# Layer 0 layer norm spread through the pair items; layer 1 projection, transpose and attention-input pipeline deepened by one stage

A Trainium2 kernel in raw Bass, reviewed for correctness before it was run.

## The reference

~~~python
import numpy as np
import jax
import jax.numpy as jnp
def _softmax(x, axis=-1):
    return jax.nn.softmax(x, axis=axis)
def _gelu(x):
    return jax.nn.gelu(x, approximate=True)
def _silu(x):
    return jax.nn.silu(x)
def _sigmoid(x):
    return jax.nn.sigmoid(x)
def _layernorm(x, axis=-1, eps=1e-5):
    m = jnp.mean(x, axis=axis, keepdims=True)
    v = jnp.var(x, axis=axis, keepdims=True)
    return (x - m) / jnp.sqrt(v + eps)
def _scatter_add(tgt, idx, src, axis=0):
    return tgt.at[idx].add(src)
def _segment_sum(src, seg, n):
    return jax.ops.segment_sum(src, seg, n)
kernel_name = 'mk_adj_preln_d2_adj_128_79e8d4'
def setup_inputs(seed: int = 0):
    np.random.seed(seed)
    _w = jnp.asarray
    def _rec_inputs():
        import jax
        import jax.numpy as jnp
        _gk = jax.random.key(seed)
        x = -0.0005207 + 1.001 * jax.random.normal(jax.random.fold_in(_gk, 1), (8192, 128), jnp.float32)
        _w = (1.0 + jnp.arange(8192, dtype=jnp.float32)) ** -0.5
        _w = _w / _w.mean()
        _pij = jnp.clip(0.00390625 * _w[:, None] * _w[None, :], 0.0, 1.0)
        _a = jax.random.uniform(jax.random.fold_in(_gk, 2), (8192, 8192)) < _pij
        _a = jnp.logical_or(_a, jnp.eye(8192, dtype=bool))
        _af = _a.astype(jnp.float32)
        _af = _af * jax.random.uniform(jax.random.fold_in(_gk, 3), (8192, 8192), jnp.float32, 0.05, 1)
        adj = _af
        return x, adj
    x, adj = _rec_inputs()
    def _L0_gnn_setup():
        import jax, jax.numpy as jnp
        import numpy as np
        N = 16384
        IN_DIM = 128
        OUT_DIM = 128
        def _message(X, A, W):
            deg = jnp.sum(A, axis=1, keepdims=True)
            A_norm = A / jnp.where(deg > 0, deg, 1.0)
            return A_norm @ X @ W
        key = jax.random.key(seed)
        k1, k2, k3, k4 = jax.random.split(key, 4)
        X = jax.random.normal(k1, (N, IN_DIM), dtype=jnp.float32)
        A = jax.random.uniform(k2, (N, N), dtype=jnp.float32)
        W_in = jax.random.normal(k3, (IN_DIM, OUT_DIM), dtype=jnp.float32) / np.sqrt(IN_DIM)
        W_out = jax.random.normal(k4, (IN_DIM, OUT_DIM), dtype=jnp.float32) / np.sqrt(IN_DIM)
        return {'X': X, 'A': A, 'W_in': W_in, 'W_out': W_out}
    _L0_gnn_all = _L0_gnn_setup()
    _L0_gnn_in = {k: v for k, v in _L0_gnn_all.items() if k in ('W_in', 'W_out', )}
    del _L0_gnn_all
    def _L1_gnn_setup():
        import jax, jax.numpy as jnp
        import numpy as np
        NEG = -9000000000000000.0
        ALPHA = 0.2
        key = jax.random.key(seed)
        k1, k2, k3, k4, k5 = jax.random.split(key, 5)
        N, F_in, F_out = (8192, 128, 128)
        x = jax.random.normal(k1, (N, F_in), dtype=jnp.float32)
        adj = jax.random.randint(k2, (N, N), 0, 2).astype(jnp.float32)
        W = jax.random.normal(k3, (F_in, F_out), dtype=jnp.float32) * (1.0 / np.sqrt(F_in))
        a1 = jax.random.normal(k4, (F_out,), dtype=jnp.float32) * (1.0 / np.sqrt(2 * F_out))
        a2 = jax.random.normal(k5, (F_out,), dtype=jnp.float32) * (1.0 / np.sqrt(2 * F_out))
        a_bias = jnp.zeros((1,), dtype=jnp.float32)
        return {'x': x, 'adj': adj, 'W': W, 'a1': a1, 'a2': a2, 'a_bias': a_bias}
    _L1_gnn_all = _L1_gnn_setup()
    _L1_gnn_in = {k: v for k, v in _L1_gnn_all.items() if k in ('W', 'a1', 'a2', 'a_bias', )}
    del _L1_gnn_all
    return {
        "x": x,
        "adj": adj,
        "L0_gnn_W_in": _L0_gnn_in["W_in"],
        "L0_gnn_W_out": _L0_gnn_in["W_out"],
        "L1_gnn_W": _L1_gnn_in["W"],
        "L1_gnn_a1": _L1_gnn_in["a1"],
        "L1_gnn_a2": _L1_gnn_in["a2"],
        "L1_gnn_a_bias": _L1_gnn_in["a_bias"],
    }
def reference(x, adj, L0_gnn_W_in, L0_gnn_W_out, L1_gnn_W, L1_gnn_a1, L1_gnn_a2, L1_gnn_a_bias):
    import jax
    import jax.numpy as jnp
    def _L0_gnn_ref(X, A, W_in, W_out):
        import jax, jax.numpy as jnp
        import numpy as np
        N = 16384
        IN_DIM = 128
        OUT_DIM = 128
        def _message(X, A, W):
            deg = jnp.sum(A, axis=1, keepdims=True)
            A_norm = A / jnp.where(deg > 0, deg, 1.0)
            return A_norm @ X @ W
        X_in = _message(X, A, W_in)
        X_out = _message(X, A.T, W_out)
        return X_in + X_out
    def _L1_gnn_ref(x, adj, W, a1, a2, a_bias):
        import jax, jax.numpy as jnp
        import numpy as np
        NEG = -9000000000000000.0
        ALPHA = 0.2
        h = x @ W
        s1 = h @ a1
        s2 = h @ a2
        e = jax.nn.leaky_relu(s1[:, None] + s2[None, :] + a_bias[0], negative_slope=ALPHA)
        e = jnp.where(adj > 0, e, NEG)
        attention = jax.nn.softmax(e, axis=1)
        return attention @ h
    h = jnp.maximum(_layernorm(x, axis=-1), 0.0)
    x = x + _L0_gnn_ref(h, adj, L0_gnn_W_in, L0_gnn_W_out)
    h = jnp.maximum(_layernorm(x, axis=-1), 0.0)
    x = x + _L1_gnn_ref(h, adj, L1_gnn_W, L1_gnn_a1, L1_gnn_a2, L1_gnn_a_bias)
    return x
_drawn_inputs = setup_inputs
def setup_inputs(seed=0):
    import zlib
    import numpy as np
    out = dict(_drawn_inputs(seed))
    spreads = {}
    factors = {}
    for name, (base, spread) in spreads.items():
        noise = np.random.default_rng([zlib.crc32(name.encode()), seed]).standard_normal(out[name].shape)
        drawn = base * np.exp(spread * noise) if base else spread * noise
        out[name] = jnp.asarray(drawn.astype(out[name].dtype))
    for name, factor in factors.items():
        out[name] = (out[name] * factor).astype(out[name].dtype)
    return out
~~~

## The kernel before

This version passed the check below.

Parts that the change does not touch are left out, as marked.

~~~python
from contextlib import ExitStack
import concourse.bass as bass
from concourse import mybir
F32 = mybir.dt.float32
F32R = mybir.dt.float32r
U8 = mybir.dt.uint8
ALU = mybir.AluOpType
ACT = mybir.ActivationFunctionType
AX_X = mybir.AxisListType.X
P = 128
EPS = 1e-5
SLOPE = 0.2
CAP = float(2.0 ** 90)
def graph_layers(nc, x, adj, w_in, w_out, w_att, a1, a2, a_bias, out):
    N, D = x.shape
    assert D == P
    NT = N // P
    IT = 4
    ROWS = IT * P
    IB = N // ROWS
    JT = 8
    COLS = JT * P
    CB = N // COLS
    STEPS = CB * IB
    SUB = JT // 2
    LNT = 8
    assert SUB == IT and CB * LNT == NT and IB == 2 * CB
    x_rows = x.rearrange("(c t p) d -> c p t d", p=P, t=LNT)
    adj_v = adj.rearrange("(b t p) (c w) -> b c p t w", t=IT, p=P, w=COLS)
    mask_dram = nc.dram_tensor("mask_scratch", (IB, P, NT, ROWS), U8, kind="Internal").ap()
    out_rows = out.rearrange("(b t p) d -> b p t d", t=IT, p=P)
    with ExitStack() as whole:
        def keep(name, shape, dt=F32):
            return whole.enter_context(nc.sbuf_tensor(name, shape, dt))
        in_sum = keep("in_sum", [P, N])
        out_sum = keep("out_sum", [P, N])
        row_parts = keep("row_parts", [P, NT, CB])
        col_parts = keep("col_parts", [P, NT, IB])
        ident = keep("ident", [P, P])
        eps = keep("eps", [P, 1])
        stats = keep("stats", [P, 2, LNT, 6])
        moments = keep("moments", [P, 2, LNT, 2])
        std = keep("std", [P, 2, LNT])
        rstd0 = keep("rstd0", [P, 2, LNT])
        newton = keep("newton", [P, 2, LNT])
        rstd = keep("rstd", [P, 2, LNT])
        shift = keep("shift", [P, 2, LNT])
        waits_done = whole.enter_context(nc.semaphore("waits_done"))
        def wait_alone(eng, sem, value):
            eng.wait_ge(sem, value)
            eng.sem_inc(waits_done, 1)
        STATS_CHAIN, FACTORS_CHAIN = 1, 5
        def norm_stats(dve, T, q, row_tile, chain, before, stats_ready):
            for t in range(T):
                ins = dve.bn_stats(stats[:, q, t, :], row_tile(t))
            ins.then_inc(chain, 1)
            wait_alone(dve, chain, before + 1)
            for t in range(T):
                ins = dve.bn_aggr(moments[:, q, t, :], stats[:, q, t, :])
            ins.then_inc(stats_ready, 1)
        def norm_factors(dve, T, q, chain, before, factors_ready):
            r0, nt, r = rstd0[:, q, 0:T], newton[:, q, 0:T], rstd[:, q, 0:T]
            dve.reciprocal(r0, std[:, q, 0:T]).then_inc(chain, 1)
            dve.wait_ge(chain, before + 1)
            dve.tensor_tensor(nt, r0, r0, ALU.mult).then_inc(chain, 1)
            dve.wait_ge(chain, before + 2)
            dve.scalar_tensor_tensor(out=nt, in0=moments[:, q, 0:T, 1], scalar=EPS,
                                     in1=nt, op0=ALU.add, op1=ALU.mult).then_inc(chain, 1)
            dve.wait_ge(chain, before + 3)
            dve.tensor_scalar(nt, nt, -0.5, 1.5, ALU.mult, ALU.add).then_inc(chain, 1)
            dve.wait_ge(chain, before + 4)
            dve.tensor_tensor(r, r0, nt, ALU.mult).then_inc(chain, 1)
            dve.wait_ge(chain, before + 5)
            dve.scalar_tensor_tensor(out=shift[:, q, 0:T], in0=moments[:, q, 0:T, 0], scalar=-1.0,
                                     in1=r, op0=ALU.mult, op1=ALU.mult).then_inc(factors_ready, 1)
        with ExitStack() as ctx:
            def sb(name, shape, dt=F32):
                return ctx.enter_context(nc.sbuf_tensor(name, shape, dt))
            def sem(name):
                return ctx.enter_context(nc.semaphore(name))
            h0 = sb("h0", [P, N])
            a_tile = sb("a_tile", [P, 2, IT, COLS])
            lie_hi = sb("lie_hi", [P, 2, COLS], F32R)
            lie_lo = sb("lie_lo", [P, 2, COLS], F32R)
            turn_hi = sb("turn_hi", [P, 2, 2, ROWS], F32R)
            turn_lo = sb("turn_lo", [P, 2, 2, ROWS], F32R)
            mask = sb("mask", [P, 2, JT, ROWS], U8)
            rowh_hi = sb("rowh_hi", [P, 2, ROWS], F32R)
            rowh_lo = sb("rowh_lo", [P, 2, ROWS], F32R)
            colh_hi = sb("colh_hi", [P, COLS], F32R)
            colh_lo = sb("colh_lo", [P, COLS], F32R)
            turned = ctx.enter_context(nc.psum_tensor("turned", [P, 2, 2, ROWS], F32))
            acc_in = ctx.enter_context(nc.psum_tensor("acc_in", [P, 2, ROWS], F32))
            acc_out = ctx.enter_context(nc.psum_tensor("acc_out", [P, 2, COLS // 2], F32))
            TURN_SLOTS = LIE_SLOTS = ACC_SLOTS = 2
            LIE_CREDIT = 2 * SUB
            MASK_CREDIT = 16
            ORDER = [(True, 0), (True, 1), (False, 0), (False, 1), (True, 2), (False, 2), (True, 3), (False, 3)]
            x_loaded = [sem(f"x_loaded{c}") for c in range(CB)]
            a_loaded = [sem(f"a_loaded{i}") for i in range(2)]
            mask_stored = [sem(f"mask_stored{i}") for i in range(2)]
            ident_zero = sem("ident_zero")
            ident_ready = sem("ident_ready")
            eps_ready = sem("eps_ready")
            sum_cleared = sem("sum_cleared")
            ln_chain = sem("ln_chain")
            stats_ready = sem("stats_ready")
            sqrt_done = sem("sqrt_done")
            factors_ready = sem("factors_ready")
            h0_ready = sem("h0_ready")
            rowh_hi_done = sem("rowh_hi_done")
            rowh_ready = sem("rowh_ready")
            colh_hi_done = sem("colh_hi_done")
            colh_ready = sem("colh_ready")
            turned_done = sem("turned_done")
            turn_hi_done = sem("turn_hi_done")
# ... lines 117 to 126 left out
            def _(sp):
# ... lines 128 to 134 left out
                load(1, 0, 1)
                with sp.Fori(1, STEPS // 2) as g:
                    for par in range(2):
                        n = 2 * g + par
# ... lines 139 to 142 left out
                for par in range(2):
                    store_mask(STEPS - 2 + par, IB - 2 + par, CB - 1, par)
                for par in range(2):
                    sp.wait_ge(mask_stored[par], MASK_CREDIT + 16 * (STEPS // 2))
            @block.tensor
            def _(pe):
                def turn(n, u, par):
# ... lines 150 to 155 left out
                    ins.then_inc(turned_done, 1)
                def lying_product(n, u, par, first):
                    pe.wait_ge(lie_ready, SUB * n + u + 1)
                    hi, lo = (h[:, par, bass.ts(u, P)] for h in (rowh_hi, rowh_lo))
                    s = u % 2
                    for i, (h, a) in enumerate(((hi, lie_hi), (hi, lie_lo), (lo, lie_hi))):
                        for half in range(2):
                            ins = pe.matmul(acc_out[:, half, :], h, a[:, s, bass.ts(half, COLS // 2)],
                                            start=(first and u == 0 and i == 0), stop=(i == 2),
                                            skip_group_check=True)
                    ins.then_inc(lie_used, 1)
                def turned_product(n, u, par, c):
# ... lines 168 to 170 left out
                    for k in range(2):
                        hi, lo = (h[:, bass.ts(2 * u + k, P)] for h in (colh_hi, colh_lo))
                        for i, (h, a) in enumerate(((hi, turn_hi), (hi, turn_lo), (lo, turn_hi))):
                            ins = pe.matmul(acc_in[:, par, :], h, a[:, s, k, :],
                                            start=(u == 0 and k == 0 and i == 0),
                                            stop=(u == SUB - 1 and k == 1 and i == 2))
                    ins.then_inc(turn_used, 1)
                def pair(c, p, first):
                    for par in range(2):
                        n = IB * c + 2 * p + par
                        new = first and par == 0
                        pe.wait_ge(a_loaded[par], 16 * ((IB // 2) * c + p + 1))
                        turn(n, 0, par)
# ... lines 184 to 187 left out
                        turn(n, 1, par)
                        lying_product(n, 1, par, False)
                        pe.wait_ge(in_added, n + 1)
                        turned_product(n, 0, par, c)
                        turn(n, 2, par)
                        turned_product(n, 1, par, c)
                        turn(n, 3, par)
                        for u in range(2, SUB):
                            lying_product(n, u, par, False)
                            turned_product(n, u, par, c)
                pe.wait_ge(ident_ready, 1)
                with pe.Fori(0, CB) as c:
                    pair(c, 0, True)
                    with pe.Fori(1, IB // 2) as p:
                        pair(c, p, False)
            @block.scalar
            def _(act):
                for c in range(CB):
                    act.dma_start(out_sum[:, bass.ts(c, LNT * P)].rearrange("p (t d) -> p t d", d=P),
                                  x_rows[c]).then_inc(x_loaded[c], 16)
                def layer_norm(c):
                    act.wait_ge(stats_ready, c + 1)
                    nc.scalar.activation(std[:, 0, :], moments[:, 0, :, 1], ACT.Sqrt, bias=eps[:, 0:1]) \
                        .then_inc(sqrt_done, 1)
                    act.wait_ge(factors_ready, c + 1)
                    for t in range(LNT):
                        at = bass.ds((c * LNT + t) * P, P)
                        ins = nc.scalar.activation(h0[:, at], out_sum[:, at], ACT.Relu,
                                                   bias=shift[:, 0, t:t + 1], scale=rstd[:, 0, t:t + 1])
                    ins.then_inc(h0_ready, 1)
                def pair(c, p):
                    for par in range(2):
                        n = IB * c + 2 * p + par
                        b = 2 * p + par
                        act.wait_ge(a_loaded[par], 16 * ((IB // 2) * c + p + 1))
                        for lying, u in ORDER:
                            m = SUB * n + u
                            s = u % 2
                            if lying:
                                act.wait_ge(lie_used, m + LIE_CREDIT - LIE_SLOTS + 1)
                                nc.scalar.activation(lie_hi[:, s, :], a_tile[:, par, u, :], ACT.Copy,
                                                     accum_out=row_parts[:, b * IT + u, bass.ds(c, 1)]) \
                                    .then_inc(lie_hi_done, 1)
                                continue
                            act.wait_ge(turned_done, m + 1)
                            act.wait_ge(turn_used, m + 1)
                            act.wait_ge(mask_done, m + 1)
                            for k in range(2):
                                ins = nc.scalar.activation(
                                    turn_hi[:, s, k, :], turned[:, s, k, :], ACT.Copy,
                                    accum_out=col_parts[:, c * JT + 2 * u + k, bass.ds(b, 1)])
                            ins.then_inc(turn_hi_done, 1)
                def save_out(c):
                    act.wait_ge(lie_used, LIE_CREDIT + SUB * IB * (c + 1))
                    nc.scalar.copy(out_sum[:, bass.ts(c, COLS)], acc_out[:, :, :].rearrange("p a b -> p (a b)")) \
                        .then_inc(out_saved, 1)
                act.wait_ge(eps_ready, 1)
                layer_norm(0)
                with act.Fori(0, CB - 1) as p:
                    pair(0, p)
                    layer_norm(p + 1)
                pair(0, CB - 1)
                save_out(0)
                with act.Fori(1, CB) as c:
                    with act.Fori(0, IB // 2) as p:
                        pair(c, p)
                    save_out(c)
            @block.vector
            def _(dve):
                dve.memset(eps[:, :], EPS).then_inc(eps_ready, 1)
                dve.sem_inc(turn_ready, TURN_SLOTS)
                dve.sem_inc(in_added, ACC_SLOTS)
                def layer_norm(c):
                    before = (STATS_CHAIN + FACTORS_CHAIN) * c
                    norm_stats(dve, LNT, 0, lambda t: out_sum[:, bass.ds((c * LNT + t) * P, P)],
                               ln_chain, before, stats_ready)
                    dve.wait_ge(sqrt_done, c + 1)
                    norm_factors(dve, LNT, 0, ln_chain, before + STATS_CHAIN, factors_ready)
                def add_in(n, b, par):
                    dve.wait_ge(turn_used, TURN_SLOTS + SUB * (n + 1))
                    rows = in_sum[:, bass.ts(b, ROWS)]
                    dve.tensor_tensor(rows, acc_in[:, par, :], rows, ALU.add).then_inc(in_added, 1)
                def pair(c, p, first=False):
                    for par in range(2):
                        n = IB * c + 2 * p + par
                        for lying, u in ORDER:
                            m = SUB * n + u
                            s = u % 2
                            if lying:
                                dve.wait_ge(lie_hi_done, m + 1)
                                dve.tensor_tensor(lie_lo[:, s, :], a_tile[:, par, u, :],
                                                  lie_hi[:, s, :].bitcast(F32), ALU.subtract).then_inc(lie_ready, 1)
                                continue
                            dve.wait_ge(turn_hi_done, m + 1)
                            dve.tensor_tensor(turn_lo[:, s, :, :].rearrange("p a b -> p (a b)"),
                                              turned[:, s, :, :].rearrange("p a b -> p (a b)"),
                                              turn_hi[:, s, :, :].rearrange("p a b -> p (a b)").bitcast(F32),
                                              ALU.subtract).then_inc(turn_ready, 1)
                            if u == 0:
                                dve.wait_ge(mask_stored[par], MASK_CREDIT + 16 * ((IB // 2) * c + p))
                            dve.tensor_scalar(mask[:, par, 2 * u:2 * u + 2, :].rearrange("p a b -> p (a b)"),
                                              turn_hi[:, s, :, :].rearrange("p a b -> p (a b)").bitcast(F32),
                                              0.0, None, ALU.is_gt).then_inc(mask_done, 1)
                            if u == 1 and not (first and par == 0):
                                add_in(n - 1, (2 * p + par + IB - 1) & (IB - 1), 1 - par)
                dve.wait_ge(x_loaded[0], 16)
                layer_norm(0)
                dve.wait_ge(sum_cleared, 1)
                pair(0, 0, first=True)
                for c in range(1, CB):
                    dve.wait_ge(x_loaded[c], 16)
                layer_norm(1)
                with dve.Fori(1, CB - 1) as p:
                    pair(0, p)
                    wait_alone(dve, h0_ready, p + 1)
                    layer_norm(p + 1)
                pair(0, CB - 1)
                with dve.Fori(1, CB) as c:
                    with dve.Fori(0, IB // 2) as p:
                        pair(c, p)
                add_in(STEPS - 1, IB - 1, 1)
            @block.gpsimd
            def _(pool):
                pool.sem_inc(turn_used, TURN_SLOTS)
                pool.sem_inc(lie_used, LIE_CREDIT)
                pool.sem_inc(mask_done, TURN_SLOTS)
                pool.sem_inc(out_saved, 1)
                for par in range(2):
                    pool.sem_inc(mask_stored[par], MASK_CREDIT)
                nc.gpsimd.memset(ident[:, :], 0.0).then_inc(ident_zero, 1)
                pool.wait_ge(ident_zero, 1)
                nc.gpsimd.affine_select(out=ident[:, :], in_=ident[:, :], compare_op=ALU.not_equal, fill=1.0,
                                        base=0, pattern=[[-1, P]], channel_multiplier=1).then_inc(ident_ready, 1)
                nc.gpsimd.memset(in_sum[:, :], 0.0).then_inc(sum_cleared, 1)
# ... lines 322 to 328 left out
                def split_columns(c):
                    pool.wait_ge(turn_used, TURN_SLOTS + SUB * IB * c)
                    pool.wait_ge(h0_ready, c + 1)
                    for u in range(SUB):
                        at = bass.ts(u, COLS // SUB)
# ... lines 334 to 336 left out
                        nc.gpsimd.tensor_tensor(colh_lo[:, at], h, colh_hi[:, at].bitcast(F32),
                                                ALU.subtract).then_inc(colh_ready, 1)
                pool.wait_ge(h0_ready, 1)
                split_rows(0, 0, 0)
                with pool.Fori(0, CB) as c:
                    split_columns(c)
                    with pool.Fori(0, IB // 2) as p:
                        for par in range(2):
                            n = IB * c + 2 * p + par
                            b = (2 * p + par + 1) & (IB - 1)
                            pool.wait_ge(h0_ready, b // 2 + 1)
                            split_rows(n + 1, b, 1 - par)
        with ExitStack() as ctx:
            def sb(name, shape, dt=F32):
                return ctx.enter_context(nc.sbuf_tensor(name, shape, dt))
            def sem(name):
                return ctx.enter_context(nc.semaphore(name))
            DE = D + 1
            SUBS = NT // 2
            CH = 8
            CHUNKS = NT // CH
            CSUB = CH // 2
# ... lines 359 to 399 left out
            bank = [ctx.enter_context(nc.psum_tensor(f"bank{i}", [P, 512], F32)) for i in range(8)]
            x_loaded = [sem(f"x1_loaded{i}") for i in range(CB)]
            weights_loaded = sem("weights_loaded")
            consts = sem("consts")
# ... lines 404 to 414 left out
            factors_chain = sem("factors_chain")
            stats_ready = sem("stats1_ready")
            sqrt_done = sem("sqrt1_done")
            factors_ready = sem("factors1_ready")
            hn_ready = sem("hn_ready")
            hn_turned = sem("hn_turned")
# ... lines 421 to 443 left out
            R_SLOTS, P_SLOTS = 2, 4
            block = ctx.enter_context(nc.Block("layer1"))
            @block.sync
            def _(sp):
                for c in range(CB):
                    if c == 0:
                        for dst, src in ((win[:, :], w_in), (wout[:, :], w_out), (watt[:, 0:D], w_att),
# ... lines 451 to 453 left out
                            sp.dma_start(dst, src).then_inc(weights_loaded, 16)
                    sp.dma_start(x1[:, bass.ts(c, LNT), :], x_rows[c]).then_inc(x_loaded[c], 16)
                def load_z(c, par):
                    sp.dma_start(z_in[:, par, :], in_sum[:, bass.ts(c, ROWS)]).then_inc(z_loaded[par], 16)
                    sp.dma_start(z_out[:, par, :], out_sum[:, bass.ts(c, ROWS)]).then_inc(z_loaded[par], 16)
                load_z(0, 0)
                load_z(1, 1)
                with sp.Fori(1, IB // 2) as g:
                    for par in range(2):
                        wait_alone(sp, projected, 2 * g + par - 1)
# ... lines 464 to 468 left out
                load_mask(0, 1, 1)
                with sp.Fori(1, IB * CHUNKS // 2) as g:
                    for s in range(2):
                        n = 2 * g + s
# ... lines 473 to 475 left out
            def _(pe):
# ... lines 477 to 479 left out
                pe.wait_ge(a1wide_ready, 1)
                pe.matmul(bank[1][:, 0:P], watt_t[:, :], a1wide[:, :], start=True, stop=True)
                pe.matmul(bank[2][:, 0:1], watt_t[:, :], a2col[:, :], start=True, stop=True).then_inc(wa_done, 1)
                pe.wait_ge(wa_ready, 2)
                def project(c, par):
                    pe.wait_ge(z_loaded[par], 32 * (c // 2 + 1))
                    pe.wait_ge(x1_ready, c + 1)
                    for t in range(IT):
                        pe.matmul(bank[par][:, bass.ts(t, D)], z_in[:, par, bass.ts(t, P)], win[:, :],
                                  start=True, stop=True)
                        ins = pe.matmul(bank[2 + par][:, bass.ts(t, D)], z_out[:, par, bass.ts(t, P)], wout[:, :],
                                        start=True, stop=True)
                    ins.then_inc(projected, 1)
                def turn_hn(c, par):
                    pe.wait_ge(hn_ready, 2 + c + 1)
                    for t in range(IT):
                        ins = pe.transpose(bank[4][:, bass.ts(t, P)], hn[:, par, bass.ts(t, P)], ident[:, :])
                    ins.then_inc(hn_turned, 1)
                def attend_inputs(c, par):
                    pe.wait_ge(hn_t_ready, c + 1)
                    pe.wait_ge(h_saved, c + 1)
                    pe.matmul(bank[5][:, 0:ROWS], wa1[:, :], hn_t[:, par, :], start=True, stop=True)
                    for t in range(IT):
                        ins = pe.matmul(bank[6 + t // 2][:, bass.ts(t % 2, DE)], hn_t[:, par, bass.ts(t, P)],
                                        watt[:, :], start=True, stop=True)
                    ins.then_inc(h_done, 1)
                project(0, 0)
                project(1, 1)
                with pe.Fori(1, IB // 2) as g:
                    for par in range(2):
                        turn_hn(2 * g + par - 2, par)
                        project(2 * g + par, par)
                        attend_inputs(2 * g + par - 2, par)
                for par in range(2):
                    turn_hn(IB - 2 + par, par)
                    attend_inputs(IB - 2 + par, par)
                pe.wait_ge(top_chain, 1)
                pe.transpose(bank[0][0:1, 0:P], top_part[:, :], ident[:, :]).then_inc(top_turned, 1)
                pe.wait_ge(top_chain, 2)
                pe.matmul(bank[1][:, 0:1], ones[0:1, :], top_one[:, :], start=True, stop=True).then_inc(top_spread, 1)
                pe.wait_ge(sum_done, IB + 1)
                for t in range(IT):
                    ins = pe.matmul(bank[2][:, 0:D], mean_w[:, :], h_sum[:, t, 0:D], start=(t == 0), stop=(t == IT - 1))
                ins.then_inc(mean_done, 1)
                pe.wait_ge(mean_saved, 1)
                def chunk(b, ch, s, par, first):
                    for i in range(CSUB):
                        j = ch * CSUB + i
                        k = (s * CSUB + i) % P_SLOTS
                        pe.wait_ge(p_ready, R_SLOTS + b * SUBS + j + 1)
                        for half in range(2):
                            for t in range(IT):
                                ins = pe.matmul(bank[IT * par + t][:, 0:DE], p_tile[:, k, half, bass.ts(t, P)],
                                                hv[:, 2 * j + half, :],
                                                start=(first and i == 0 and half == 0), stop=(i == CSUB - 1 and half == 1),
                                                skip_group_check=True)
                        ins.then_inc(p_used, 1)
                with pe.Fori(0, IB // 2) as g:
                    for par in range(2):
                        b = 2 * g + par
                        pe.wait_ge(acc_free, b + 1)
                        for s in range(2):
                            pe.wait_ge(hv_ready, s + 1)
                            chunk(b, s, s, par, s == 0)
                        with pe.Fori(1, CHUNKS // 2) as cp:
                            for s in range(2):
                                pe.wait_ge(hv_ready, 2 * cp + s + 1)
                                chunk(b, 2 * cp + s, s, par, False)
            @block.scalar
            def _(act):
                act.wait_ge(watt_turned, 1)
                nc.scalar.copy(watt_t[:, :], bank[0][:, 0:D]).then_inc(watt_t_ready, 1)
                act.wait_ge(wa_done, 1)
                nc.scalar.copy(wa1[:, :], bank[1][:, 0:P]).then_inc(wa_ready, 1)
                nc.scalar.copy(watt[:, D:DE], bank[2][:, 0:1]).then_inc(wa_ready, 1)
                def root(c, par):
                    act.wait_ge(stats_ready, c + 1)
                    nc.scalar.activation(std[:, par, 0:IT], moments[:, par, 0:IT, 1], ACT.Sqrt, bias=eps[:, 0:1]) \
                        .then_inc(sqrt_done, 1)
                def normalise(c, par):
                    act.wait_ge(factors_ready, c + 1)
                    for t in range(IT):
                        ins = nc.scalar.activation(hn[:, par, bass.ts(t, P)], x1[:, c * IT + t, :], ACT.Relu,
                                                   bias=shift[:, par, t:t + 1], scale=rstd[:, par, t:t + 1])
                    ins.then_inc(hn_ready, 1)
                def copy_turned(c, par):
                    act.wait_ge(hn_turned, c + 1)
                    nc.scalar.copy(hn_t[:, par, :], bank[4][:, :]).then_inc(hn_t_ready, 1)
                def save(c):
                    act.wait_ge(h_done, c + 1)
                    nc.scalar.copy(in_sum[:, bass.ts(c, ROWS)], bank[5][:, :])
                    for half in range(2):
                        ins = nc.scalar.copy(hv[:, bass.ds(c * IT + 2 * half, 2), :],
                                             bank[6 + half][:, 0:2 * DE].rearrange("p (t d) -> p t d", d=DE))
                    ins.then_inc(h_saved, 1)
                root(0, 0)
                root(1, 1)
                normalise(0, 0)
                with act.Fori(1, IB // 2) as g:
                    for par in range(2):
                        c = 2 * g + par
                        copy_turned(c - 2, par)
                        root(c, par)
                        normalise(c - 1, 1 - par)
                        save(c - 2)
                copy_turned(IB - 2, 0)
                normalise(IB - 1, 1)
                save(IB - 2)
                copy_turned(IB - 1, 1)
                save(IB - 1)
                s2 = hv[:, :, D]
                act.wait_ge(top_chain, 6)
                nc.scalar.activation(w_col[:, :], s2, ACT.Exp, bias=w_bias[:, 0:1], scale=1 - SLOPE).then_inc(w_ready, 1)
                nc.scalar.activation(v_col[:, :], s2, ACT.Exp, bias=v_bias[:, 0:1], scale=SLOPE).then_inc(v_ready, 1)
                def c_of(b, par):
                    nc.scalar.activation(c_row[:, par, :], in_sum[:, bass.ts(b, ROWS)], ACT.Exp,
                                         bias=c_bias[:, 0:1], scale=1 - SLOPE).then_inc(c_raw, 1)
                def chunk(b, ch, s, par):
                    for i in range(CSUB):
                        j = ch * CSUB + i
                        act.wait_ge(p_ready, b * SUBS + j + 1)
                        for half in range(2):
                            ins = nc.scalar.activation(r_tile[:, i % 2, half, :], c_row[:, par, :], ACT.Relu,
                                                       bias=minus1[:, 0:1], scale=w_col[:, bass.ds(2 * j + half, 1)])
                        ins.then_inc(r_ready, 1)
                c_of(0, 0)
                act.wait_ge(w_ready, 1)
                with act.Fori(0, IB // 2) as g:
                    for par in range(2):
                        b = 2 * g + par
                        act.wait_ge(c_ready, b + 1)
                        chunk(b, 0, 0, par)
                        c_of((b + 1) & (IB - 1), 1 - par)
                        with act.Fori(1, CHUNKS) as ch:
                            chunk(b, ch, 0, par)
            @block.vector
            def _(dve):
# ... lines 617 to 626 left out
                dve.wait_ge(weights_loaded, 96)
                dve.tensor_scalar(a1wide[:, :], ones[:, :], a1col[:, 0:1], None, ALU.mult).then_inc(a1wide_ready, 1)
                dve.tensor_reduce(degree[:, 0, :], row_parts[:, :, :], AX_X, ALU.add)
                dve.tensor_reduce(degree[:, 1, :], col_parts[:, :, :], AX_X, ALU.add).then_inc(deg_chain, 1)
                dve.wait_ge(deg_chain, 1)
                dve.tensor_scalar(positive[:, :, :], degree[:, :, :], 0.0, None, ALU.is_gt).then_inc(deg_chain, 1)
                dve.wait_ge(deg_chain, 2)
                dve.tensor_tensor(guarded[:, :, :], degree[:, :, :], positive[:, :, :], ALU.mult).then_inc(deg_chain, 1)
# ... lines 635 to 642 left out
                def residual(c, par):
# ... lines 644 to 657 left out
                    wait_alone(dve, x1_ready, 2 + c + 1)
                    norm_stats(dve, IT, par, lambda t: x1[:, c * IT + t, :], stats_chain, c, stats_ready)
                def factors(c, par):
                    dve.wait_ge(hn_ready, c + 1)
                    dve.wait_ge(sqrt_done, c + 1)
                    norm_factors(dve, IT, par, factors_chain, FACTORS_CHAIN * c, factors_ready)
                for c in range(CB):
                    dve.wait_ge(x_loaded[c], 16)
                residual(0, 0)
                residual(1, 1)
                factors(0, 0)
                with dve.Fori(1, IB // 2) as g:
                    for par in range(2):
                        c = 2 * g + par
# ... lines 672 to 680 left out
                dve.wait_ge(top_chain, 3)
                dve.tensor_scalar(w_bias[:, :], top[:, :], SLOPE - 1, None, ALU.mult)
                dve.tensor_scalar(v_bias[:, :], top[:, :], -SLOPE, None, ALU.mult).then_inc(top_chain, 1)
                dve.tensor_tensor(top_b[:, :], top[:, :], bias[:, :], ALU.add).then_inc(top_chain, 1)
                dve.wait_ge(top_chain, 5)
                dve.tensor_scalar(c_bias[:, :], top_b[:, :], 1 - SLOPE, None, ALU.mult).then_inc(top_chain, 1)
                dve.wait_ge(mean_done, 1)
                dve.tensor_copy(h_mean[:, :], bank[2][:, 0:D]).then_inc(mean_saved, 1)
                def cap(b, par):
                    dve.wait_ge(c_raw, b + 1)
                    dve.tensor_scalar(c_row[:, par, :], c_row[:, par, :], CAP, None, ALU.min).then_inc(c_ready, 1)
                def chunk(b, ch, s):
                    for i in range(CSUB):
# ... lines 694 to 701 left out
                EVAC = 3
                def finish(b, par):
                    dve.wait_ge(p_used, P_SLOTS + SUBS * (b + 1))
                    for t in range(IT):
                        ins = dve.tensor_scalar(empty[:, t:t + 1], bank[IT * par + t][:, D:DE], 0.0, None, ALU.is_equal)
                    ins.then_inc(evac_chain, 1)
                    dve.wait_ge(evac_chain, EVAC * b + 1)
# ... lines 709 to 724 left out
                    ins.then_inc(y_ready, 1)
                def row_block(g, par, first):
                    b = 2 * g + par
                    for s in range(2):
                        dve.wait_ge(m_loaded[s], 16 * (b * CHUNKS // 2 + 1))
                        chunk(b, s, s)
                    cap(b + 1, 1 - par)
                    if not first:
                        finish(b - 1, 1 - par)
                    with dve.Fori(1, CHUNKS // 2) as cp:
                        for s in range(2):
                            dve.wait_ge(m_loaded[s], 16 * (b * CHUNKS // 2 + cp + 1))
                            chunk(b, 2 * cp + s, s)
                dve.wait_ge(mean_saved, 1)
                cap(0, 0)
                row_block(0, 0, True)
                row_block(0, 1, False)
                with dve.Fori(1, IB // 2) as g:
# ... lines 743 to 772 left out
_INS = ["x", "adj", "L0_gnn_W_in", "L0_gnn_W_out", "L1_gnn_W", "L1_gnn_a1", "L1_gnn_a2", "L1_gnn_a_bias"]
def kernel(**inputs):
# ... lines 775 to 780 left out
    for name in _INS:
        a = _np.ascontiguousarray(inputs[name])
        arrays[f"in_{name}_dram"] = a
        args.append(nc.dram_tensor(f"in_{name}_dram", a.shape, _mybir.dt.from_np(a.dtype), kind="ExternalInput").ap())
    out = nc.dram_tensor("out_0_dram", inputs["x"].shape, _mybir.dt.float32, kind="ExternalOutput").ap()
# ... lines 786 to 789 left out
~~~

## The change

In layer 0 the next chunk's layer norm no longer sits between two pairs. Its statistics, square root, factors and Relu tiles are placed among the items of the current pair, so that ACT and DVE keep feeding PE. In layer 1, PE and ACT run `attend_inputs`, `copy_turned` and `save` three blocks behind the projection instead of two, so that PE projects the next block rather than waiting for a normalised tile to return. The arithmetic is meant to stay the same.

~~~diff
--- before.py
+++ after.py
@@ -94,8 +94,10 @@
             acc_out = ctx.enter_context(nc.psum_tensor("acc_out", [P, 2, COLS // 2], F32))
             TURN_SLOTS = LIE_SLOTS = ACC_SLOTS = 2
             LIE_CREDIT = 2 * SUB
             MASK_CREDIT = 16
+            NORM_STATS, NORM_ROOT, NORM_FACTORS = (0, 1), (0, 3), (0, 4)
+            NORM_TILES = {(0, 5): (0, 1), (0, 6): (2, 3), (0, 7): (4, 5), (1, 0): (6, 7)}
             ORDER = [(True, 0), (True, 1), (False, 0), (False, 1), (True, 2), (False, 2), (True, 3), (False, 3)]
             x_loaded = [sem(f"x_loaded{c}") for c in range(CB)]
             a_loaded = [sem(f"a_loaded{i}") for i in range(2)]
             mask_stored = [sem(f"mask_stored{i}") for i in range(2)]
@@ -204,24 +206,30 @@
             def _(act):
                 for c in range(CB):
                     act.dma_start(out_sum[:, bass.ts(c, LNT * P)].rearrange("p (t d) -> p t d", d=P),
                                   x_rows[c]).then_inc(x_loaded[c], 16)
-                def layer_norm(c):
+                def root(c):
                     act.wait_ge(stats_ready, c + 1)
                     nc.scalar.activation(std[:, 0, :], moments[:, 0, :, 1], ACT.Sqrt, bias=eps[:, 0:1]) \
                         .then_inc(sqrt_done, 1)
+                def normalise(c, tiles):
                     act.wait_ge(factors_ready, c + 1)
-                    for t in range(LNT):
+                    for t in tiles:
                         at = bass.ds((c * LNT + t) * P, P)
                         ins = nc.scalar.activation(h0[:, at], out_sum[:, at], ACT.Relu,
                                                    bias=shift[:, 0, t:t + 1], scale=rstd[:, 0, t:t + 1])
-                    ins.then_inc(h0_ready, 1)
-                def pair(c, p):
+                    if LNT - 1 in tiles:
+                        ins.then_inc(h0_ready, 1)
+                def pair(c, p, norm=None):
                     for par in range(2):
                         n = IB * c + 2 * p + par
                         b = 2 * p + par
                         act.wait_ge(a_loaded[par], 16 * ((IB // 2) * c + p + 1))
-                        for lying, u in ORDER:
+                        for item, (lying, u) in enumerate(ORDER):
+                            if norm is not None and (par, item) == NORM_ROOT:
+                                root(norm)
+                            if norm is not None and (par, item) in NORM_TILES:
+                                normalise(norm, NORM_TILES[par, item])
                             m = SUB * n + u
                             s = u % 2
                             if lying:
                                 act.wait_ge(lie_used, m + LIE_CREDIT - LIE_SLOTS + 1)
@@ -241,12 +249,12 @@
                     act.wait_ge(lie_used, LIE_CREDIT + SUB * IB * (c + 1))
                     nc.scalar.copy(out_sum[:, bass.ts(c, COLS)], acc_out[:, :, :].rearrange("p a b -> p (a b)")) \
                         .then_inc(out_saved, 1)
                 act.wait_ge(eps_ready, 1)
-                layer_norm(0)
+                root(0)
+                normalise(0, range(LNT))
                 with act.Fori(0, CB - 1) as p:
-                    pair(0, p)
-                    layer_norm(p + 1)
+                    pair(0, p, p + 1)
                 pair(0, CB - 1)
                 save_out(0)
                 with act.Fori(1, CB) as c:
                     with act.Fori(0, IB // 2) as p:
@@ -256,22 +264,28 @@
             def _(dve):
                 dve.memset(eps[:, :], EPS).then_inc(eps_ready, 1)
                 dve.sem_inc(turn_ready, TURN_SLOTS)
                 dve.sem_inc(in_added, ACC_SLOTS)
-                def layer_norm(c):
-                    before = (STATS_CHAIN + FACTORS_CHAIN) * c
+                def layer_stats(c):
                     norm_stats(dve, LNT, 0, lambda t: out_sum[:, bass.ds((c * LNT + t) * P, P)],
-                               ln_chain, before, stats_ready)
+                               ln_chain, (STATS_CHAIN + FACTORS_CHAIN) * c, stats_ready)
+                def layer_factors(c):
                     dve.wait_ge(sqrt_done, c + 1)
-                    norm_factors(dve, LNT, 0, ln_chain, before + STATS_CHAIN, factors_ready)
+                    norm_factors(dve, LNT, 0, ln_chain, (STATS_CHAIN + FACTORS_CHAIN) * c + STATS_CHAIN,
+                                 factors_ready)
                 def add_in(n, b, par):
                     dve.wait_ge(turn_used, TURN_SLOTS + SUB * (n + 1))
                     rows = in_sum[:, bass.ts(b, ROWS)]
                     dve.tensor_tensor(rows, acc_in[:, par, :], rows, ALU.add).then_inc(in_added, 1)
-                def pair(c, p, first=False):
+                def pair(c, p, norm=None, first=False):
                     for par in range(2):
                         n = IB * c + 2 * p + par
-                        for lying, u in ORDER:
+                        for item, (lying, u) in enumerate(ORDER):
+                            if norm is not None and (par, item) == NORM_STATS:
+                                layer_stats(norm)
+                            if norm is not None and (par, item) == NORM_FACTORS:
+                                dve.wait_ge(h0_ready, norm)
+                                layer_factors(norm)
                             m = SUB * n + u
                             s = u % 2
                             if lying:
                                 dve.wait_ge(lie_hi_done, m + 1)
@@ -290,18 +304,17 @@
                                               0.0, None, ALU.is_gt).then_inc(mask_done, 1)
                             if u == 1 and not (first and par == 0):
                                 add_in(n - 1, (2 * p + par + IB - 1) & (IB - 1), 1 - par)
                 dve.wait_ge(x_loaded[0], 16)
-                layer_norm(0)
+                layer_stats(0)
+                layer_factors(0)
                 dve.wait_ge(sum_cleared, 1)
-                pair(0, 0, first=True)
-                for c in range(1, CB):
+                dve.wait_ge(x_loaded[1], 16)
+                pair(0, 0, norm=1, first=True)
+                for c in range(2, CB):
                     dve.wait_ge(x_loaded[c], 16)
-                layer_norm(1)
                 with dve.Fori(1, CB - 1) as p:
-                    pair(0, p)
-                    wait_alone(dve, h0_ready, p + 1)
-                    layer_norm(p + 1)
+                    pair(0, p, norm=p + 1)
                 pair(0, CB - 1)
                 with dve.Fori(1, CB) as c:
                     with dve.Fori(0, IB // 2) as p:
                         pair(c, p)
@@ -504,16 +517,23 @@
                                         watt[:, :], start=True, stop=True)
                     ins.then_inc(h_done, 1)
                 project(0, 0)
                 project(1, 1)
-                with pe.Fori(1, IB // 2) as g:
-                    for par in range(2):
-                        turn_hn(2 * g + par - 2, par)
-                        project(2 * g + par, par)
-                        attend_inputs(2 * g + par - 2, par)
-                for par in range(2):
-                    turn_hn(IB - 2 + par, par)
-                    attend_inputs(IB - 2 + par, par)
+                project(2, 0)
+                turn_hn(0, 0)
+                project(3, 1)
+                attend_inputs(0, 0)
+                turn_hn(1, 1)
+                with pe.Fori(2, IB // 2) as g:
+                    for par in range(2):
+                        c = 2 * g + par
+                        project(c, par)
+                        attend_inputs(c - 3, 1 - par)
+                        turn_hn(c - 2, par)
+                for c in range(IB - 3, IB):
+                    attend_inputs(c, c % 2)
+                    if c + 1 < IB:
+                        turn_hn(c + 1, (c + 1) % 2)
                 pe.wait_ge(top_chain, 1)
                 pe.transpose(bank[0][0:1, 0:P], top_part[:, :], ident[:, :]).then_inc(top_turned, 1)
                 pe.wait_ge(top_chain, 2)
                 pe.matmul(bank[1][:, 0:1], ones[0:1, :], top_one[:, :], start=True, stop=True).then_inc(top_spread, 1)
@@ -574,20 +594,26 @@
                     ins.then_inc(h_saved, 1)
                 root(0, 0)
                 root(1, 1)
                 normalise(0, 0)
-                with act.Fori(1, IB // 2) as g:
+                root(2, 0)
+                normalise(1, 1)
+                copy_turned(0, 0)
+                root(3, 1)
+                normalise(2, 0)
+                save(0)
+                with act.Fori(2, IB // 2) as g:
                     for par in range(2):
                         c = 2 * g + par
-                        copy_turned(c - 2, par)
+                        copy_turned(c - 3, 1 - par)
                         root(c, par)
                         normalise(c - 1, 1 - par)
-                        save(c - 2)
-                copy_turned(IB - 2, 0)
-                normalise(IB - 1, 1)
-                save(IB - 2)
-                copy_turned(IB - 1, 1)
-                save(IB - 1)
+                        save(c - 3)
+                for c in range(IB - 3, IB):
+                    copy_turned(c, c % 2)
+                    if c == IB - 3:
+                        normalise(IB - 1, 1)
+                    save(c)
                 s2 = hv[:, :, D]
                 act.wait_ge(top_chain, 6)
                 nc.scalar.activation(w_col[:, :], s2, ACT.Exp, bias=w_bias[:, 0:1], scale=1 - SLOPE).then_inc(w_ready, 1)
                 nc.scalar.activation(v_col[:, :], s2, ACT.Exp, bias=v_bias[:, 0:1], scale=SLOPE).then_inc(v_ready, 1)
~~~

## The check

The check is the build for the chip, then a run in the instruction-level simulator with its race detector on. The run must end, and the outputs must be finite and agree with the reference within bounds. The ways it can end:

A. it passes
B. a data race: two accesses to the same memory (SBUF, PSUM or DRAM) that nothing orders, a PSUM bank conflict among them
C. a semaphore race: a wait that different increments can meet, or an increment or clear that is not ordered with a wait and can change what the wait sees
D. deadlock or hang: instructions wait on each other for ever, whether the build finds the cycle, the simulator stops, or the run times out
E. NaN or inf turns up in an output or on the way
F. wrong values: finite, but they differ from the reference by more than the check allows
G. a read of memory that was never written or still holds another tile's data, or an access out of bounds
H. the build refuses the kernel: no space, an operand or instruction that the hardware rules do not allow, or a check of the builder such as low-precision accumulation
I. the chip stops the program with an error

## The review, before the run

**Layer 0, cross-engine order (highest risk).** `pair(0, p, p + 1)` runs for p = 0..6 on ACT. On DVE it is one peeled call with norm=1, then `Fori(1, CB - 1)` with norms 2..7. Both engines therefore run norms 1..7 once each.

Order within step n = 2p:
- DVE issues `layer_stats` before item 1. It needs only ACT's item 0.
- ACT runs `root` before item 3 and waits for `stats_ready` = norm+1.
- DVE runs the factors before item 4. By then it has passed item 3, whose `add_in(n - 1)` needs only PE's step n-1.
- ACT waits for `factors_ready` before item 5.

Each wait points back to an earlier item, so no cycle forms. Pool needs `h0_ready` = p+2 only for step 2p+2. ACT gives it at (1, 0) of pair p, because only tiles (6, 7) satisfy `LNT - 1 in tiles`.

**Layer 0 buffers.**
- `rstd`, `shift`: `dve.wait_ge(h0_ready, norm)` precedes the factors, so all eight tiles of norm-1 have been read.
- `moments`, `stats`: these are now rewritten before that wait. ACT's read by `root(norm-1)` is closed by the earlier `sqrt_done` wait. DVE's own last read of `moments` is followed by `factors_ready`, ACT's `normalise`, ACT's later `lie_hi_done`, and DVE's wait on it.
- `std`: `root(norm)` follows `stats_ready`, which DVE raises after its old reciprocal.
- `ln_chain`: one stats increment and five factors increments per norm. The bases 6c and 6c+1 match.
- `out_sum`: `x_loaded[1]` is waited on before the peeled pair and chunks 2..7 before the loop. `save_out(0)` comes after every norm.
- The h0 wait is no longer a `wait_alone`, but the next engine instruction is now the reciprocal. Layer 1's `factors` already puts two run-time waits there.

**Layer 1 PE/ACT order.** Steady trip c:
- PE: project(c), attend(c-3), turn(c-2).
- ACT: copy_turned(c-3), root(c), normalise(c-1), save(c-3).

Buffers:
- `bank[4]`: turn(c-2) follows attend(c-3), whose `hn_t_ready` wait means that copy_turned(c-3) has finished reading.
- `bank[5..7]`: attend(c) waits for `h_saved` = c+1, which means save(c-1) given the initial credit of one that attend(0) needs.
- `hn`: normalise(c-1) overwrites the slot of c-3 after copy_turned(c-3), which waited for turn(c-3).
- `hn_t`: copy_turned(c) follows turn(c), which follows attend(c-2) on PE.
- Banks 0..3: project(c) still waits for `x1_ready` = c+1, the evacuation of c-2.
- `z` slots: SP still gates on `projected`.
- `in_sum`: save(c-3) writes a block whose DMA read finished before project(c-3).

**Layer 1 counts and ends.**
- Peeled PE: project 0..3, turn 0 and 1, attend 0. The loop c = 4..15 gives project 4..15, attend 1..12, turn 2..13. The tail gives attend 13, turn 14, attend 14, turn 15, attend 15.
- ACT: roots 0..3 then 4..15; normalise 0..2, 3..14, 15; copy_turned and save 0, 1..12, 13..15.
- Every block appears once, in order, and the parities `1 - par` and `c % 2` match.
- In the tail, normalise(15) follows copy_turned(13), so hn slot 1 is free. turn(15) waits for `hn_ready` = 18, which is two credits plus sixteen.

**Layer 1 deadlock.** ACT's root(c) needs residual(c), hence project(c), which PE issues first in trip c. attend(c-3) needs ACT's first instruction of trip c, which needs only turn(c-3) from PE's previous trip. save(c-3) needs attend(c-3) from the same trip. No cycle appears.

**Least trusted place.** The DVE loop body of layer 1 is partly left out. If it waited on save(c-2) at trip c, ACT would first stop at root(c+1), and the two would hang. Nine lines are missing. `residual`, `factors`, the last `factors` and the three `top_chain` steps with their waits fill exactly nine, and the later `top_chain` counts agree. Such a wait is unlikely.

**Numerics, shapes.** The operations, operands and tile indices are the same as before. Dynamic slices stay in range: c-3 runs 1..12 and norm 1..7.

Chances: A 89, B 4, C 1, D 3, E 0.5, F 1, G 0.5, H 1, I 0.

Forecast: A

## The result

The version passed the check.

## An earlier try

An earlier version of this change failed with a data race:

~~~text
RaceCondition: Single-core race (core 0)
WRITE(hn) without proper synchronization with prior op READ(hn) which is PE instruction #10489, but this WRITE is only synchronized with PE instructions through #10488.
Prior Instruction I-2331 :  PE Matmult wait:S[hn_ready]>=R[PE_tmp_2310] out=[dt.float32@bank4_set:[[512, 128], [1, 128]]] in=[dt.float32@ident_set:[[128, 128], [1, 128]], dt.float32@hn_set+512:[[1024, 128], [1, 128]]] start_tensor_calc=True stop_tensor_calc=True is_transpose=True tile_size=(128, 128) tile_position=(0, 0) 
Current Instruction I-3297 : ACT Activation wait:S[factors1_ready]>=16 out=[dt.float32@hn_set+512:[[1024, 128], [1, 128]]] in=[dt.float32@x1_set+7680:[[8192, 128], [1, 128]], dt.float32@shift_set+8:[[16, 128], [1, 1]], dt.float32@rstd_set+8:[[16, 128], [1, 1]], 0] func=ActivationFunctionType.Relu 
~~~

From that version to this one:

~~~diff
--- before.py
+++ after.py
@@ -602,21 +602,22 @@
                 normalise(2, 0)
                 save(0)
                 with act.Fori(2, IB // 2) as g:
                     for par in range(2):
                         c = 2 * g + par
                         copy_turned(c - 3, 1 - par)
                         root(c, par)
                         normalise(c - 1, 1 - par)
                         save(c - 3)
-                normalise(IB - 1, 1)
                 for c in range(IB - 3, IB):
                     copy_turned(c, c % 2)
+                    if c == IB - 3:
+                        normalise(IB - 1, 1)
                     save(c)
                 s2 = hv[:, :, D]
                 act.wait_ge(top_chain, 6)
                 nc.scalar.activation(w_col[:, :], s2, ACT.Exp, bias=w_bias[:, 0:1], scale=1 - SLOPE).then_inc(w_ready, 1)
                 nc.scalar.activation(v_col[:, :], s2, ACT.Exp, bias=v_bias[:, 0:1], scale=SLOPE).then_inc(v_ready, 1)
                 def c_of(b, par):
                     nc.scalar.activation(c_row[:, par, :], in_sum[:, bass.ts(b, ROWS)], ACT.Exp,
                                          bias=c_bias[:, 0:1], scale=1 - SLOPE).then_inc(c_raw, 1)
                 def chunk(b, ch, s, par):
~~~

## Why

**The tail of `hn` decides the matter.** In layer 1, `hn` has two slots. `normalise(c - 1, 1 - par)` overwrites the slot that `turn_hn(c - 3)` reads on PE.

The wait inside `normalise`, `act.wait_ge(factors_ready, c + 1)`, does not name that read. DVE's `factors` waits for `hn_ready` and `sqrt_done`, and neither reports a PE transpose. What orders the two directly is `copy_turned(c - 3, 1 - par)`, placed before it on ACT. In the loop `root(c)` may order them as well, through block c's projection, which PE issues after `turn_hn(c - 3)` (the lines of `residual` are left out); in the tail no projection follows `turn_hn(13)`. Its `act.wait_ge(hn_turned, c + 1)` passes only when the transposes of that block are complete.

The rule holds in three places:
- Prologue: `copy_turned(0, 0)` stands before `normalise(2, 0)`.
- Loop: `copy_turned(c - 3, 1 - par)` stands before `normalise(c - 1, 1 - par)`.
- Tail: `copy_turned(13, 1)` stands before `normalise(IB - 1, 1)`, through `if c == IB - 3:`.

**The earlier try shows the slip.** It had `normalise(IB - 1, 1)` before the tail loop. At that point ACT had passed `copy_turned(12)` and `save(12)`, so it knew of PE only through `attend_inputs(12)`. In PE's last trip (c = 15), `turn_hn(13, 1)` follows `attend_inputs(12, 0)` directly.

The report fits exactly. The write is `hn_set+512` (slot 1) from `x1_set+7680`, and 7680 = 60 × 128, which is tile 0 of block 15. The read is a transpose at `hn_set+512`, PE instruction #10489, with synchronization only "through #10488". The later version moves that one line and passes.

**`bank[4]`, one buffer.** PE runs `attend_inputs(c - 3, 1 - par)` before `turn_hn(c - 2, par)`. The `hn_t_ready` wait in the first means that ACT's copy has read the bank. With the two swapped, PE could overwrite the bank under `copy_turned(c - 3)`; `hn_ready` would report only `normalise(c - 2)`, which ACT issues earlier. Not run.

**`hn_t` and banks 5 to 7.** `copy_turned(c)` follows `turn_hn(c)`, which follows `attend_inputs(c - 2)` on PE. `attend_inputs` itself waits for `h_saved` before it overwrites the banks that `save` reads.

**Layer 0 placement.** DVE handles item 0, then issues `layer_stats`. ACT issues its item 0 and reaches `root` before item 3. DVE does the factors before item 4, and ACT first needs them before item 5. Each of these waits points to work that the other engine reaches without first needing the instruction that waits.

Had `NORM_ROOT` been (0, 0), ACT would wait for `stats_ready` before its item 0. DVE would wait for that item's `lie_hi_done` before the statistics, and both would stop. Not run.

**Layer 0 reuse.** `rstd` and `shift` are guarded by `dve.wait_ge(h0_ready, norm)`. DVE's earlier waits on ACT items that follow those Relu tiles imply the same order, so the explicit line looks redundant. `moments` may be rewritten earlier for the same reason.

**Counts.** Norm 0 runs before the pairs and norms 1 to 7 once each on both engines. `ln_chain` rises by six per norm, matching its bases. `h0_ready` rises once per norm, with tile 7. In layer 1 every block from 0 to 15 is projected, turned and attended once.

**Not settled.** Parts of layer 1's DVE loop and the starting credits are left out of the listing. The pass shows that they fit, not how. No run shows whether the new schedule is faster.

## On a chip

No chip run is shown, so real timing and any gain in speed stay open. The Trainium skill's page "ScalarE: Activation LUTs" gives the Sqrt table a loose error budget; the Newton step in `norm_factors` was there before the change and still follows the Sqrt.

## The review in hindsight

The forecast was right, and the step that bears most on it is the line "In the tail, normalise(15) follows copy_turned(13), so hn slot 1 is free." That is the very order whose absence made the earlier try race. The review also derived the general form for the loop, "normalise(c-1) overwrites the slot of c-3 after copy_turned(c-3)", and then checked it again at the end of the pipeline, where the pattern is written out by hand.

It named the partly omitted DVE loop as the least trusted place and counted the missing lines against the known steps. The run ended, so no such hang exists. Its trust was ranked a little off: the hand-written tail was the place where the earlier try of this change had gone wrong, and its `hn` reuse got one short sentence. That is a matter of emphasis, not an error.

## What to carry to other kernels

When a software pipeline is deepened, extend the steady-state trip past its last index and check that the hand-written prologue and tail keep the same order of operations on each engine. For each two-slot buffer, name the wait that proves that the last reader has finished; a wait for the inputs of the new write, such as `factors_ready` here, need not cover the old reader. A wait for a consumer's completion can stand in a neighbouring step, so moving a line past that step can remove the protection without touching any semaphore.
